# A change to a kernel

A Trainium2 kernel in raw Bass. Each change is traced through the code before it is run; then its result is given, and at the end why.

## The inputs

From the reference program:

~~~python
kernel_name = 'mk_conv_preact_d1_conv_nchw256_r2_ec796a'
_drawn_inputs = setup_inputs
def setup_inputs(seed: int=0):
    np.random.seed(seed)
    _w = jnp.asarray
    def _rec_inputs():
        import jax
        import jax.numpy as jnp
        _gk = jax.random.key(seed)
        x = -0.0002928 + 1 * jax.random.normal(jax.random.fold_in(_gk, 1), (4, 128, 32, 32), jnp.float32)
        return x
    x = _rec_inputs()
    def _L0_conv_setup():
        import jax, jax.numpy as jnp
        import numpy as np
        THRESHOLD = 10.0
        K = 24
        EPS = 1e-09
        BN_EPS = 1e-05
        key = jax.random.key(seed)
        k0, k1, k2, k3 = jax.random.split(key, 4)
        B, C, H, W = (4, 128, 32, 32)
        x = jax.random.normal(k0, (B, C, H, W), jnp.float32)
        fc_w = jax.random.normal(k1, (C, C), jnp.float32) * (1.0 / np.sqrt(C))
        fc_b = jax.random.normal(k2, (C,), jnp.float32) * 0.01
        dist_w = jax.random.normal(k3, (32, C), jnp.float32) * (1.0 / np.sqrt(C))
        bn_gamma = jnp.ones((C,), jnp.float32)
        bn_beta = jnp.zeros((C,), jnp.float32)
        return {'x': x, 'fc_w': fc_w, 'fc_b': fc_b, 'dist_w': dist_w, 'bn_gamma': bn_gamma, 'bn_beta': bn_beta}
    _L0_conv_all = _L0_conv_setup()
    _L0_conv_in = {k: v for k, v in _L0_conv_all.items() if k in ('fc_w', 'fc_b', 'dist_w', 'bn_gamma', 'bn_beta')}
    del _L0_conv_all
    return {'x': x, 'L0_conv_fc_w': _L0_conv_in['fc_w'], 'L0_conv_fc_b': _L0_conv_in['fc_b'], 'L0_conv_dist_w': _L0_conv_in['dist_w'], 'L0_conv_bn_gamma': _L0_conv_in['bn_gamma'], 'L0_conv_bn_beta': _L0_conv_in['bn_beta']}
def setup_inputs(seed=0):
    import zlib
    import numpy as np
    out = dict(_drawn_inputs(seed))
    spreads = {'L0_conv_bn_gamma': (1.0, 0.2), 'L0_conv_bn_beta': (0.0, 0.1)}
    factors = {}
    for name, (base, spread) in spreads.items():
        noise = np.random.default_rng([zlib.crc32(name.encode()), seed]).standard_normal(out[name].shape)
        drawn = base * np.exp(spread * noise) if base else spread * noise
        out[name] = jnp.asarray(drawn.astype(out[name].dtype))
    for name, factor in factors.items():
        out[name] = (out[name] * factor).astype(out[name].dtype)
    return out
~~~

## The kernel

This version passes the check below. Parts that the changes do not touch are left out, as marked.

~~~python
from contextlib import ExitStack
import concourse.bass as bass
from concourse import mybir
from concourse.alu_op_type import AluOpType as ALU
import numpy as np
ACT = mybir.ActivationFunctionType
AX = mybir.AxisListType
F32 = mybir.dt.float32
BF16 = mybir.dt.bfloat16
F32R = mybir.dt.float32r
I32 = mybir.dt.int32
P = 128
B, C, N, E = 4, 128, 1024, 32
TILES = N // P
ALL = B * TILES
HALF = N // 2
TH = TILES // 2
PIECES = 3
T_PIECES = 2
NEAREST = 24
CHUNK = 64
CHUNKS = N // CHUNK
GROUP = 4
GN_EPS, BN_EPS = 1e-5, 1e-5
assert GN_EPS == BN_EPS
KEYS = 10
HS = TILES
HTS = 5
NEAR = 18
SCALE_AT = {TILES + 5: 0, 2 * TILES + 5: 1, 3 * TILES + 3: 2}
THRS = 8
FLAGS = 3
XBUFS = 3
AHEAD = 4
SCALE_STEPS = {1: 4, 2: 4, 3: 3}
EMB_STEPS = {1: 1, 6: 2, 11: 3}
X_MIDDLE = {0: (0, 0), 1: (0, 1), 5: (1, 0), 6: (1, 1), 10: (2, 0), 13: (2, 1), 20: (3, 0), 21: (3, 1)}
X_LOW = {0: (0, 0), 1: (0, 1), 5: (1, 0), 6: (1, 1), 11: (2, 0), 14: (2, 1), 20: (3, 0), 21: (3, 1)}
WIDEN_STEPS = [{7: (0, 1), 8: (2, 3), 9: (4, 5), 11: (6,), 12: (7,)}] * 2 +\
    [{7: (0, 1), 8: (2, 3), 9: (4, 5), 10: (6,), 11: (7,)}, {6: (0, 1), 7: (2, 3)}]
X_STEPS = {3: [(1, 0)], 4: [(1, 1)], 8: [(2, 0)], 9: [(2, 1)], 18: [(3, 0), (3, 1)]}
X_DRAINS = {0: [(0, 0), (0, 1)], 4: [(1, 0)], 5: [(1, 1)], 9: [(2, 0)], 10: [(2, 1)], 18: [(3, 0), (3, 1)]}
T_BLOCKS = HALF // (C + 1)
T_BANKS = -(-TILES // T_BLOCKS)
ROWS = E + 2
SECOND = P // 2
TURN = 3 * E
LAST_IN = -float(np.nextafter(np.float32(100), np.float32(200))) / 2
FIRST_OUT = -float(np.nextafter(np.float32(-2 * LAST_IN), np.float32(200))) / 2
UNDER = P - 0.5
UNDER_BITS = int(np.float32(UNDER).view(np.int32))
STEEP = 2.0 ** 80
KEY_SCALE = float(np.nextafter(np.float32(1), np.float32(0))) * STEEP
SELF_NOISE = 2.0 ** -11
SELF_MOST = 49.0
LOWEST = -3.0e38
HIGHEST = -1.0e-20
C_GROUP, C_IDENT, C_SQ, C_LR = 0, P, 2 * P, 3 * P
C_ONE = C_LR + 4
C_END = C_ONE + 1
def constants():
    c = np.zeros((P, C_END), np.float32)
    c[:, C_GROUP:C_GROUP + P] = np.kron(np.eye(P // GROUP), np.full((GROUP, GROUP), 1.0 / GROUP))
    c[:, C_IDENT:C_IDENT + P] = np.eye(P)
    c[:, C_ONE] = 1.0
    for row in (0, SECOND):
        for copy in (0, SECOND):
            c[row:row + E, C_SQ + copy + E:C_SQ + copy + E + 2] = -0.5
        c[row:row + E, C_LR] = c[row:row + E, C_LR + 2] = 1.0
        c[row + E, C_LR + 1] = c[row + E + 1, C_LR] = 1.0
        c[row + E, C_LR + 2] = c[row + E + 1, C_LR + 3] = 1.0
    return c
def halves():
    return [(h, slice(h * HALF, (h + 1) * HALF)) for h in range(2)]
def build(nc, x, fc_wT, fc_b, dist_wide, gamma, beta, const, norm_rows, inv_rows, out):
    ctx = ExitStack()
    with ctx:
        def sb(name, shape, dt=F32):
            return ctx.enter_context(nc.sbuf_tensor(name, shape, dt))
        def ps(name, shape, dt=F32):
            return ctx.enter_context(nc.psum_tensor(name, shape, dt))
        def sem(name):
            return ctx.enter_context(nc.semaphore(name))
        x_sb = sb("x_sb", [P, B, N])
        xn = sb("xn", [P, B, N])
        y = xn
        cst = sb("cst", [P, C_END])
        wT = sb("wT", [P, C])
        dW = sb("dW", [P, P])
        gb = sb("gb", [P, 2])
        bias = sb("bias", [P, 1])
        ident_b = sb("ident_b", [P, P], BF16)
        gn_stats = sb("gn_stats", [P, B, 2, 6])
        gn_mv = sb("gn_mv", [P, B, 2])
        gn_dm = sb("gn_dm", [P, B])
        gn_q = sb("gn_q", [P, B])
        gn_nm = sb("gn_nm", [P, B])
        gn_sd = sb("gn_sd", [P, B])
        gn_rs = sb("gn_rs", [P, B])
        eps_col = sb("eps_col", [P, 1])
        minus_half = sb("minus_half", [P, 2])
        warm = sb("warm", [P, 1])
        filler = sb("filler", [P, HALF], BF16)
        esq = sb("esq", [P, HALF])
        left = sb("left", [P, 2, N])
        right = sb("right", [P, 2, HALF])
        nsq = sb("nsq", [P, B, TILES])
        vast = sb("vast", [P, TILES])
        noise = sb("noise", [P, B, TILES])
        x32 = sb("x32", [P, N])
        xr32 = sb("xr32", [P, N])
        xp = sb("xp", [P, XBUFS, TILES, PIECES * C + 1], BF16)
        key = sb("key", [P, KEYS, N])
        cand = sb("cand", [P, 2, CHUNKS, 8])
        cwork = sb("cwork", [P, 2, CHUNKS * 8 + 8])
        top = sb("top", [P, THRS, 3, 8])
        bound = sb("bound", [P, THRS])
        marks = sb("marks", [P, THRS], BF16)
        one_b = sb("one_b", [P, 1], BF16)
        most = sb("most", [P, 1])
        least = sb("least", [P, 1])
        work = sb("work", [P, N])
        H = sb("H", [P, HS, N], BF16)
        HT = sb("HT", [P, HTS, TILES, P], BF16)
        wide = sb("wide", [P, 2, TILES, HALF], F32R)
        cs = sb("cs", [P, B, TILES])
        rdv = sb("rdv", [P, B, TILES])
        inv = sb("inv", [P, 2, P])
        rde = sb("rde", [P, TILES])
        t32 = sb("t32", [P, N])
        tp = sb("tp", [P, T_PIECES, N], F32R)
        dvb = sb("dvb", [P, 2, N])
        prod = sb("prod", [P, 2, HALF])
        bn_st = sb("bn_st", [P, B * 2 + 1, 6])
        bn_mv = sb("bn_mv", [P, 2])
        centre = sb("centre", [P, 2])
        bn_s = sb("bn_s", [P, 4])
        pg = ps("pg", [P, 2, HALF])
        pt = ps("pt", [P, T_BANKS, HALF])
        po = ps("po", [P, 2, HALF])
        misc = ps("misc", [P, HALF])
        names = ("const_in d_in w_in x_in0 x_in1 x_in23 out_done setup ones_cols gstat gmean gdm gvar gsd gscale "
                 "xn0_ready xn_ready filled drained po_filled po_drained e_sq n_filled l_made r_made norm_out "
                 "x_hi x_cast x_res x_mid "
                 "x_lo limited signed marked flagged flag_read noise_made key_used h_ready h_used bank_summed t_scaled t_hi "
                 "t_lo widened widened_last gvar_in bn_var rdv_ready turned inv_copied rdv_out dvb_in spread dvb_made o_ready o_used y_ready step slow_step stats_done bn_sd "
                 "bn_affine silu_done summed filler_set").split()
        s = {n: sem("s_" + n) for n in names}
        norm_in = [sem(f"s_norm_in{b}") for b in range(B)]
        ht_in = [sem(f"s_ht_in{i}") for i in range(HTS)]
        def x_cols(b, t, q, wide=C):
            at = q * C + (q > 0)
            return xp[:, b % XBUFS, t, at:at + wide]
        T_GROUPS = [[(0, 3), (3, 1)], [(4, 2), (6, 2)]]
        def flag_at(g, n):
            row = g % FLAGS * (E)
            return misc[row:row + 1, 0:n]
        def least_at(g):
            row = g % FLAGS * (E)
            return least[row:row + 1, 0:1]
        g_sums = [misc, misc, pt[:, 0, :]]
        block = ctx.enter_context(nc.Block())
        first_pairs = [("key", 0, t) for t in range(AHEAD)]
        def pairs_of_step(b, t):
            got = []
            k = b * TILES + t + AHEAD
            if k < ALL:
                got.append(("key", k // TILES, k % TILES))
            if (B - 1, 0) in X_STEPS.get(b * TILES + t, []):
                got.append(("x", B - 1, 0))
            return got
        pair = {f: p for p, f in enumerate(first_pairs + [f for b in range(B) for t in range(TILES)
                                                           for f in pairs_of_step(b, t)])}
        po_pair = {("emb", 0): 0, ("x", 0): 1, ("emb", 1): 2, ("x", 1): 3, ("emb", 2): 4, ("x", 2): 5, ("emb", 3): 6}
        def x_bank(b, h):
            return (po if ("x", b) in po_pair else pg)[:, h, :]
        GATHER = {(b, t): (b - 1, 8) for b in range(1, B - 1) for t in (5, 6, 7)}
        GATHER.update({(2, 0): (0, 8), (B - 1, 3): (1, 8)})
        GATHER.update({(B - 1, 4): (B - 2, 12), (B - 1, 5): (B - 2, 12), (B - 1, 6): (B - 2, 8)})
        GROUPS = [(a, a + 1) for a in range(0, ALL - 6, 2)] + [(a,) for a in range(ALL - 6, ALL)]
        LEAD = {g[0]: i for i, g in enumerate(GROUPS)}
        TAIL_OF = {g[-1]: i for i, g in enumerate(GROUPS)}
        RELEASE = {k: [] for k in range(ALL + 1)}
# ... lines 184 to 190 left out
        SCATTER = {k: [] for k in range(ALL)}
        for a in range(0, ALL - 6, 2):
            step = a + (4 if a >= NEAR else 5)
            SCATTER[step] += [a]
            SCATTER[step if (a + 2) % TILES == 0 else step + 1] += [a + 1]
        SCATTER[ALL - 3] += [ALL - 6]
        SCATTER[ALL - 2] += [ALL - 5]
        SCATTER[ALL - 1] += [ALL - 4]
        WIDEN = {k: [] for k in range(ALL)}
# ... lines 200 to 203 left out
        def parts(b):
            return [(0, HALF), (HALF, 3 * HALF // 2), (3 * HALF // 2, N)] if b == B - 1 else [(0, HALF), (HALF, N)]
        def out_bank(b, i):
            a, z = parts(b)[i]
            return (pt if b == B - 1 else po)[:, i, 0:z - a]
        FIRST = [(0, HALF // 2), (HALF // 2, HALF), (HALF, N)]
        SILUS = [(b, a, z) for b in range(B) for a, z in (FIRST if b == 0 else parts(b) if b == B - 1 else [(0, N)])]
        SUMS = [(b, a, z) for b in range(B) for a, z in (FIRST if b == 0 else parts(b))]
        def silus_before(b, z):
            return 1 + [sb == b and sa < z <= sz for sb, sa, sz in SILUS].index(True)
        @block.sync
        def _(sp):
            sp.dma_start(x_sb[:, 0, 0:HALF], x[0, :, 0:HALF]).then_inc(s["x_in0"], 16)
            sp.dma_start(cst[:, :], const).then_inc(s["const_in"], 16)
            sp.wait_ge(s["x_in0"], 32)
            sp.dma_start(x_sb[:, 1, :], x[1]).then_inc(s["x_in1"], 16)
            sp.dma_start(x_sb[:, 2:B, :], x[2:B].rearrange("b c n -> c b n")).then_inc(s["x_in23"], 16)
            def norms_out(b):
                sp.wait_ge(s["r_made"], b + 1)
                sp.dma_start(norm_rows[b, :].rearrange("(h n) -> h n", h=2),
                             right[E:SECOND + E + 1:SECOND, b % 2, :]).then_inc(s["norm_out"], 16)
            def norms_in(b):
                sp.wait_ge(s["norm_out"], 16 * (b + 1))
                sp.dma_start(nsq[:, b, :], norm_rows[b, :].rearrange("(t p) -> p t", p=P),
                             allow_slow_non_contiguous=True).then_inc(norm_in[b], 16)
            def inverse_out(b):
                sp.wait_ge(s["inv_copied"], b + 1)
                sp.dma_start(inv_rows[b, :].rearrange("(t p) -> t p", p=P), inv[TURN:TURN + TILES, b % 2, :])\
                    .then_inc(s["rdv_out"], 16)
            def inverse_in(b):
                if b > 1:
                    sp.wait_ge(s["o_used"], 2 * (b - 1))
                sp.wait_ge(s["rdv_out"], 16 * (b + 1))
                sp.dma_start(dvb[:, b % 2, :], inv_rows[b:b + 1, :].to_broadcast([P, N])).then_inc(s["dvb_in"], 16)
            def transpose(b, t):
                k = b * TILES + t
                if k >= HTS:
                    sp.wait_ge(s["widened"], k - HTS + 1)
                sp.wait_ge(s["h_ready"], k + 1)
                sp.dma_start_transpose(HT[:, k % HTS, :, :], H[:, k % HS, :]).then_inc(ht_in[k % HTS], 16)
# ... lines 244 to 247 left out
            for b in range(B):
                for t in range(TILES):
# ... lines 250 to 252 left out
                    if b > 0 and t == 3:
                        inverse_in(b - 1)
                    for step, image in EMB_STEPS.items():
                        if image > 1 and b * TILES + t == step - 1:
                            norms_out(image)
                        if image > 1 and b * TILES + t == step:
                            norms_in(image)
            for i, (b, a, z) in enumerate(SUMS):
                sp.wait_ge(s["summed"], i + 1)
                sp.dma_start(out[b, :, a:z], y[:, b, a:z]).then_inc(s["out_done"], 16)
            sp.wait_ge(s["out_done"], 16 * len(SUMS))
        @block.tensor
        def _(pe):
            ident = cst[:, C_IDENT:C_IDENT + P]
            group = cst[:, C_GROUP:C_GROUP + P]
            sqsum = cst[:, C_SQ:C_SQ + P]
            def group_means(k, a, z):
                pe.wait_ge(s["gstat"], k + 1)
                pe.matmul(g_sums[k][:, 0:z - a], group, gn_mv[:, a:z, 0], start=True, stop=True).then_inc(s["gmean"], 1)
            def group_variances(k, a, z):
                pe.wait_ge(s["gdm"], k + 1)
                pe.matmul(g_sums[k][:, B:B + z - a], group, gn_q[:, a:z], start=True, stop=True).then_inc(s["gvar"], 1)
            def bank_free(p, h):
                if p > 0:
                    pe.wait_ge(s["drained"], 2 * (p - 1) + h + 1)
            def po_free(item, h):
                if po_pair[item] > 0:
                    pe.wait_ge(s["po_drained"], 2 * (po_pair[item] - 1) + h + 1)
            def embed(b):
                pe.wait_ge(s["d_in"], 16)
                if b > 0:
                    pe.wait_ge(s["xn_ready"], b)
# ... lines 285 to 293 left out
            def norms(b):
                pe.wait_ge(s["e_sq"], b + 1)
                for h in range(2):
                    for row, half in ((0, h), (SECOND, 1 - h)):
                        rows = slice(row, row + SECOND)
                        src = slice(half * SECOND, half * SECOND + E)
                        mm = pe.matmul(po[rows, h, :], sqsum[src, rows], esq[src, :], start=False, stop=True,
                                       skip_group_check=True)
                    mm.then_inc(s["n_filled"], 1)
            def fill_x(b, h):
                if b == 0:
                    pe.wait_ge(s["w_in"], 16 * 4)
                if ("x", b) in po_pair:
                    po_free(("x", b), h)
                else:
                    bank_free(pair["x", b, 0], h)
                for i in range(TH):
                    n = h * HALF + i * P
                    mm = pe.matmul(x_bank(b, h)[:, i * C:(i + 1) * C], xn[:, b, n:n + P], wT[:, :], start=True, stop=True,
                                   skip_group_check=True)
                mm.then_inc(s["po_filled" if ("x", b) in po_pair else "filled"], 1)
            def fill_key(b, t):
                p = pair["key", b, t]
                if t == 0:
                    pe.wait_ge(s["r_made"], b + 1)
                    pe.wait_ge(s["l_made"], 2 * b + 2)
                for h in range(2):
                    bank_free(p, h)
                    rows = slice(h * SECOND, (h + 1) * SECOND)
                    at = (t * P + h * HALF) % N
                    pe.matmul(pg[:, h, :], left[rows, b % 2, at:at + P], right[rows, b % 2, :],
                              start=True, stop=True).then_inc(s["filled"], 1)
            def flag(k):
                if k not in TAIL_OF:
                    return
                i = TAIL_OF[k]
                n = len(GROUPS[i])
                pe.wait_ge(s["marked"], i + 1)
                if i >= FLAGS:
                    pe.wait_ge(s["flag_read"], i - FLAGS + 1)
                a = GROUPS[i][0] % THRS
                pe.matmul(flag_at(i, n), one_b[:, :], marks[:, a:a + n], start=True, stop=True,
                          skip_group_check=True).then_inc(s["flagged"], 1)
            def scatter(k):
                b, t = divmod(k, TILES)
                if t == 0:
                    pe.wait_ge(s["x_lo"], 2 * (b + 1))
                    if b == 0:
                        pe.wait_ge(s["ones_cols"], 1)
                        pe.wait_ge(s["gvar_in"], 1)
                    if b > 0:
# ... lines 345 to 379 left out
            def turn_inverse(b):
                pe.wait_ge(s["rdv_ready"], b + 1)
                if b > 0:
                    pe.wait_ge(s["inv_copied"], b)
                pe.matmul(misc[TURN:TURN + TILES, 2 * TILES:2 * TILES + P], rdv[:, b, :], ident, start=True, stop=True,
                          skip_group_check=True).then_inc(s["turned"], 1)
            def spread_inverse(b):
                pe.wait_ge(s["rdv_ready"], b + 1)
                for h in range(2):
                    pe.wait_ge(s["drained"], 2 * (len(pair) - 1) + h + 1)
                    for i in range(TH):
                        t = h * TH + i
                        mm = pe.matmul(pg[:, h, i * P:(i + 1) * P], rdv[:, b, t:t + 1].to_broadcast([P, P]), ident,
                                       start=True, stop=True, skip_group_check=True)
                    mm.then_inc(s["spread"], 1)
            def keep_busy(n):
                for i in range(n):
                    pe.matmul(pt[:, 1, :], filler[:, 0:P], filler[:, :], start=True, stop=True,
                              skip_group_check=True)
            pe.wait_ge(s["filler_set"], 1)
            keep_busy(12)
            pe.wait_ge(s["const_in"], 16)
            group_means(0, 0, 1)
            keep_busy(2)
            group_variances(0, 0, 1)
            keep_busy(4)
            embed(0)
            norms(0)
            group_means(1, 1, 2)
            keep_busy(3)
            fill_key(0, 0)
            group_variances(1, 1, 2)
            fill_key(0, 1)
            fill_key(0, 2)
            fill_key(0, 3)
            for h in range(2):
                fill_x(0, h)
            group_means(2, 2, B)
            keep_busy(3)
            for b in range(B):
                for t in range(TILES):
                    k = b * TILES + t
                    if k + AHEAD < ALL:
                        fill_key((k + AHEAD) // TILES, (k + AHEAD) % TILES)
                    early = k >= ALL - 3
                    if early:
                        flag(k - 1)
                    for kk in SCATTER[k]:
                        scatter(kk)
                    if k in EMB_STEPS:
                        embed(EMB_STEPS[k])
                    if k - 1 in EMB_STEPS:
                        norms(EMB_STEPS[k - 1])
                    for bb, h in X_STEPS.get(k, []):
                        fill_x(bb, h)
                    if k == 1:
                        group_variances(2, 2, B)
                    if b > 0 and t == SCALE_STEPS[b]:
                        turn_inverse(b - 1)
                    if (b, t) in GATHER:
                        gather(*GATHER[b, t])
                    if k > 0 and not early:
                        flag(k - 1)
            flag(ALL - 1)
            scatter(ALL - 3)
            scatter(ALL - 2)
            scatter(ALL - 1)
            spread_inverse(B - 1)
            gather(B - 1, len(parts(B - 1)) * T_PIECES * TILES)
        @block.scalar
        def _(act):
            act.dma_start(x_sb[:, 0, HALF:N], x[0, :, HALF:N]).then_inc(s["x_in0"], 16)
            act.dma_start(dW[:, :], dist_wide).then_inc(s["d_in"], 16)
            act.dma_start(wT[:, :], fc_wT).then_inc(s["w_in"], 16)
            act.dma_start(bias[:, :], fc_b).then_inc(s["w_in"], 16)
            act.dma_start(gb[:, 0:1], gamma).then_inc(s["w_in"], 16)
            act.dma_start(gb[:, 1:2], beta).then_inc(s["w_in"], 16)
            act.wait_ge(s["setup"], 1)
            act.activation(warm[:, :], eps_col[:, :], ACT.Sqrt)
            def group_sd(k, a, z):
                act.wait_ge(s["gvar"], k + 1)
                act.activation(gn_sd[:, a:z], g_sums[k][:, B:B + z - a], ACT.Sqrt, bias=eps_col[:, :]).then_inc(s["gsd"], 1)
            def squares(b):
                act.wait_ge(s["po_filled"], 2 * po_pair["emb", b] + 1)
                act.activation(esq[:, :], po[:, 0, :], ACT.Square).then_inc(s["e_sq"], 1)
            def copy_left(b, h):
                act.wait_ge(s["n_filled"], 2 * b + h + 1)
                act.activation(left[:, b % 2, h * HALF:(h + 1) * HALF], po[:, h, :], ACT.Identity,
                               scale=cst[:, C_LR:C_LR + 1], bias=cst[:, C_LR + 1:C_LR + 2]).then_inc(s["l_made"], 1)
            def copy_right(b):
                if b > 1:
                    act.wait_ge(s["norm_out"], 16 * (b - 1))
                act.activation(right[:, b % 2, :], po[:, 0, :], ACT.Identity, scale=cst[:, C_LR + 2:C_LR + 3],
                               bias=cst[:, C_LR + 3:C_LR + 4]).then_inc(s["r_made"], 1)
            def operands(b, h):
                copy_left(b, h)
                if h == 0:
                    copy_right(b)
                    act.wait_ge(s["r_made"], b + 1)
                act.wait_ge(s["l_made"], 2 * b + h + 1)
                act.sem_inc(s["po_drained"], 1)
            def first_operands():
                copy_left(0, 1)
                act.wait_ge(s["r_made"], 1)
                copy_left(0, 0)
                act.wait_ge(s["l_made"], 2)
                for h in range(2):
                    act.sem_inc(s["po_drained"], 1)
            def drain_x(b, h):
                cols = slice(h * HALF, (h + 1) * HALF)
                if ("x", b) in po_pair:
                    act.wait_ge(s["po_filled"], 2 * po_pair["x", b] + h + 1)
                else:
                    act.wait_ge(s["filled"], 2 * pair["x", b, 0] + h + 1)
                if b > 0:
                    act.wait_ge(s["x_lo"], 2 * (b - 1) + h + 1)
                act.activation(x32[:, cols], x_bank(b, h), ACT.Copy).then_inc(s["x_hi"], 1)
                act.wait_ge(s["x_hi"], 2 * b + h + 1)
                act.sem_inc(s["po_drained" if ("x", b) in po_pair else "drained"], 1)
            def drain_key(b, t):
                p = pair["key", b, t]
                k = b * TILES + t
                for h, cols in halves():
                    act.wait_ge(s["filled"], 2 * p + h + 1)
                    if h == 0 and k >= KEYS:
                        act.wait_ge(s["key_used"], k - KEYS + 1)
                    act.activation(key[:, k % KEYS, cols], pg[:, h, :], ACT.Copy).then_inc(s["drained"], 1)
            def adjacency(k):
                b, t = divmod(k, TILES)
                act.wait_ge(s["limited"], k + 1)
                if k >= HS:
                    act.wait_ge(s["h_used"], k - HS + 1)
                    act.wait_ge(ht_in[(k - HS) % HTS], 16 * ((k - HS) // HTS + 1))
                act.activation(H[:, k % HS, :], key[:, k % KEYS, :], ACT.Sigmoid, scale=KEY_SCALE,
                               bias=bound[:, k % THRS:k % THRS + 1], accum_out=cs[:, b, t:t + 1]).then_inc(s["signed"], 1)
            def mark(k):
                if k not in TAIL_OF:
# ... lines 517 to 521 left out
                if g[0] == 0:
                    act.wait_ge(s["setup"], 5)
                if k >= THRS:
                    act.wait_ge(s["flagged"], [k - THRS in g for g in GROUPS].index(True) + 1)
                act.activation(marks[:, at:at + len(g)], cs[:, b, t:t + len(g)], ACT.Sigmoid, scale=-STEEP,
                               bias=most[:, :]).then_inc(s["marked"], 1)
            def t_high(b):
                if b > 0:
                    act.wait_ge(s["o_ready"], 2 * b)
                for h, cols in halves():
                    act.wait_ge(s["t_scaled"], 2 * b + h + 1)
                    act.activation(tp[:, 0, cols], t32[:, cols], ACT.Copy).then_inc(s["t_hi"], 1)
            def copy_inverse(b):
                if b > 1:
                    act.wait_ge(s["rdv_out"], 16 * (b - 1))
                act.wait_ge(s["turned"], b + 1)
                act.activation(inv[TURN:TURN + TILES, b % 2, :], misc[TURN:TURN + TILES, 2 * TILES:2 * TILES + P], ACT.Copy)\
                    .then_inc(s["inv_copied"], 1)
            def widen_last():
                act.wait_ge(ht_in[(ALL - 1) % HTS], 16 * ((ALL - 1) // HTS + 1))
                act.activation(wide[:, 1, TH:TILES, HALF - P:HALF], HT[:, (ALL - 1) % HTS, TH:TILES, :], ACT.Copy)\
                    .then_inc(s["widened_last"], 1)
            def spread_copy(b):
                for h, cols in halves():
                    act.wait_ge(s["spread"], h + 1)
                    act.activation(dvb[:, b % 2, cols], pg[:, h, :], ACT.Copy).then_inc(s["dvb_made"], 1)
            group_sd(0, 0, 1)
            squares(0)
            first_operands()
            drain_key(0, 0)
            group_sd(1, 1, 2)
            drain_key(0, 1)
            drain_key(0, 2)
            act.activation(warm[:, :], eps_col[:, :], ACT.Sigmoid)
            drain_key(0, 3)
            for b in range(B):
                for t in range(TILES):
                    k = b * TILES + t
                    if k > 0:
                        adjacency(k - 1)
                        mark(k - 1)
                    if b > 0 and t == SCALE_STEPS[b] + 1:
                        t_high(b - 1)
                    if k - 2 in EMB_STEPS:
                        operands(EMB_STEPS[k - 2], 1)
                    if b > 0 and t == SCALE_STEPS[b] + 1:
                        copy_inverse(b - 1)
                    if k + AHEAD < ALL:
                        drain_key((k + AHEAD) // TILES, (k + AHEAD) % TILES)
                    if k in EMB_STEPS:
                        squares(EMB_STEPS[k])
                    if k - 1 in EMB_STEPS:
                        operands(EMB_STEPS[k - 1], 0)
                    for bb, h in X_DRAINS.get(k, []):
                        drain_x(bb, h)
            adjacency(ALL - 1)
            mark(ALL - 1)
            t_high(B - 1)
            widen_last()
            spread_copy(B - 1)
            act.activation(warm[:, :], eps_col[:, :], ACT.Silu)
            act.wait_ge(s["bn_affine"], 2)
            for b, a, z in SILUS:
                act.activation(y[:, b, a:z], y[:, b, a:z], ACT.Silu, scale=bn_s[:, 2:3],
                               bias=bn_s[:, 3:4]).then_inc(s["silu_done"], 1)
        @block.gpsimd
        def _(pool):
            pool.memset(filler[:, :], 1.0).then_inc(s["filler_set"], 1)
            pool.memset(eps_col[:, :], GN_EPS).then_inc(s["setup"], 1)
            pool.memset(minus_half[:, :], -0.5).then_inc(s["setup"], 1)
            pool.memset(one_b[:, :], 1.0).then_inc(s["setup"], 1)
            pool.memset(cwork[:, 1, CHUNKS * 8:CHUNKS * 8 + 8], LAST_IN).then_inc(s["setup"], 1)
            pool.memset(most[:, :], (NEAREST + 0.5) * STEEP).then_inc(s["setup"], 1)
            def normalise(b):
                pool.tensor_scalar(xn[:, b, :], x_sb[:, b, :], gn_nm[:, b:b + 1], gn_rs[:, b:b + 1],
                                   ALU.add, ALU.mult).then_inc(s["xn_ready"], 1)
            def x_tiles(a, h):
                return a[:, h * HALF:(h + 1) * HALF].rearrange("p (t c) -> p t c", c=C)
            def x_piece(b, h, q):
                return x_cols(b, slice(h * TH, (h + 1) * TH), q)
            def x_middle(b, h):
                pool.wait_ge(s["x_hi"], 2 * b + h + 1)
                if b >= XBUFS:
                    pool.wait_ge(s["h_used"], TILES * (b - XBUFS + 1))
                pool.tensor_copy(x_piece(b, h, 0), x_tiles(x32, h)).then_inc(s["x_cast"], 1)
                pool.wait_ge(s["x_cast"], 2 * b + h + 1)
                pool.tensor_tensor(x_tiles(xr32, h), x_tiles(x32, h), x_piece(b, h, 0), ALU.subtract)\
                    .then_inc(s["x_res"], 1)
                pool.wait_ge(s["x_res"], 2 * b + h + 1)
                pool.tensor_copy(x_piece(b, h, 1), x_tiles(xr32, h)).then_inc(s["x_mid"], 1)
            def x_low(b, h):
                pool.wait_ge(s["x_mid"], 2 * b + h + 1)
                pool.tensor_tensor(x_piece(b, h, 2), x_tiles(xr32, h), x_piece(b, h, 1), ALU.subtract)\
                    .then_inc(s["x_lo"], 1)
            def t_low(b):
                for h, cols in halves():
                    pool.wait_ge(s["t_hi"], 2 * b + h + 1)
                    pool.tensor_tensor(tp[:, 1, cols], t32[:, cols], tp[:, 0, cols].bitcast(F32), ALU.subtract)\
                        .then_inc(s["t_lo"], 1)
            def widen(k):
                b, t = divmod(k, TILES)
                pool.wait_ge(ht_in[k % HTS], 16 * (k // HTS + 1))
                if b > 0 and t % TH == 0:
                    pool.wait_ge(s["o_ready"], 2 * (b - 1) + t // TH + 1)
                pool.tensor_copy(wide[:, t // TH, :, t % TH * P:(t % TH + 1) * P], HT[:, k % HTS, :, :]).then_inc(s["widened"], 1)
            def widen_last():
                pool.wait_ge(ht_in[(ALL - 1) % HTS], 16 * ((ALL - 1) // HTS + 1))
                pool.tensor_copy(wide[:, 1, 0:TH, HALF - P:HALF], HT[:, (ALL - 1) % HTS, 0:TH, :]).then_inc(s["widened_last"], 1)
            def residual(b, h):
                pool.wait_ge(s["o_used"], 2 * b + h + 1)
                pool.tensor_tensor(y[:, b, h * HALF:(h + 1) * HALF], prod[:, h, :], xn[:, b, h * HALF:(h + 1) * HALF],
                                   ALU.add).then_inc(s["y_ready"], 1)
            def group_inverse():
                pool.wait_ge(s["gvar_in"], 1)
                pool.wait_ge(s["setup"], 2)
                pool.tensor_tensor(gn_rs[:, 2:B], gn_sd[:, 2:B], minus_half[:, :], ALU.pow).then_inc(s["gscale"], 1)
            def self_noise(b):
                pool.wait_ge(norm_in[b], 16)
                if b > 0:
                    pool.wait_ge(s["noise_made"], 3 * b)
                pool.tensor_scalar(vast[:, :], nsq[:, b, :], -SELF_MOST / SELF_NOISE, LOWEST, ALU.is_lt, ALU.mult)\
                    .then_inc(s["noise_made"], 1)
                pool.tensor_scalar(noise[:, b, :], nsq[:, b, :], SELF_NOISE, HIGHEST, ALU.mult, ALU.min)\
                    .then_inc(s["noise_made"], 1)
                pool.wait_ge(s["noise_made"], 3 * b + 2)
                pool.tensor_tensor(noise[:, b, :], noise[:, b, :], vast[:, :], ALU.add).then_inc(s["noise_made"], 1)
            self_noise(0)
            pool.wait_ge(s["gscale"], 2)
            pool.wait_ge(s["x_in1"], 16)
            normalise(1)
            pool.wait_ge(s["const_in"], 16)
            pool.tensor_copy(ident_b[:, :], cst[:, C_IDENT:C_IDENT + P]).then_inc(s["setup"], 1)
            for b in range(B):
                for t in range(TILES):
                    k = b * TILES + t
                    if k in X_MIDDLE:
                        x_middle(*X_MIDDLE[k])
                    if k in X_LOW:
                        x_low(*X_LOW[k])
                    if k == 3:
                        group_inverse()
                        pool.wait_ge(s["gscale"], 3)
                        pool.wait_ge(s["x_in23"], 16)
                        normalise(2)
                    if k == 7:
                        normalise(3)
                    if t == TILES - 2 and b + 1 < B:
                        self_noise(b + 1)
                    if b > 0 and t == SCALE_STEPS[b] + 1:
                        t_low(b - 1)
                    for kk in WIDEN[k]:
                        widen(kk)
                    if b > 1 and t in (5, 6):
                        residual(b - 2, t - 5)
            widen(ALL - 2)
            for h in range(2):
                residual(B - 2, h)
            widen_last()
            pool.wait_ge(s["bn_var"], 1)
            pool.tensor_tensor(bn_s[:, 1:2], bn_s[:, 0:1], minus_half[:, 0:1], ALU.pow).then_inc(s["bn_sd"], 1)
        @block.vector
        def _(dve):
            chain = [0]
            def signal(ins):
                chain[0] += 1
                ins.then_inc(s["step"], 1)
                return chain[0]
            def link(ins):
                dve.wait_ge(s["step"], signal(ins))
            def group_stats(a, z):
                for b in range(a, z):
                    for h in range(2):
                        ins = dve.bn_stats(gn_stats[:, b, h, :], x_sb[:, b, h * HALF:(h + 1) * HALF])
                return signal(ins)
            def group_moments(a, z):
                for b in range(a, z):
                    ins = dve.bn_aggr(gn_mv[:, b, :], gn_stats[:, b, :, :])
                ins.then_inc(s["gstat"], 1)
            def group_scale(k, a, z):
                dve.wait_ge(s["gmean"], k + 1)
                moved = signal(dve.tensor_tensor(gn_dm[:, a:z], gn_mv[:, a:z, 0], g_sums[k][:, 0:z - a], ALU.subtract))
                signal(dve.tensor_scalar(gn_nm[:, a:z], g_sums[k][:, 0:z - a], -1.0, None, ALU.mult))
                dve.wait_ge(s["step"], moved)
                for b in range(a, z):
                    ins = dve.scalar_tensor_tensor(gn_q[:, b:b + 1], gn_dm[:, b:b + 1], gn_dm[:, b:b + 1],
                                                   gn_mv[:, b:b + 1, 1], ALU.mult, ALU.add)
                ins.then_inc(s["gdm"], 1)
            def group_inverse(k, a, z):
                dve.wait_ge(s["gsd"], k + 1)
                dve.reciprocal(gn_rs[:, a:z], gn_sd[:, a:z]).then_inc(s["gscale"], 1)
            def candidates(k, chunks):
                if 0 in chunks:
                    dve.wait_ge(s["drained"], 2 * pair["key", k // TILES, k % TILES] + (1 if k == 0 else 2))
                for c in chunks:
                    if k == 0 and c == CHUNKS // 2:
                        dve.wait_ge(s["drained"], 2 * pair["key", 0, 0] + 2)
                    ins = dve.max(cand[:, k % 2, c, :], key[:, k % KEYS, c * CHUNK:(c + 1) * CHUNK])
                if CHUNKS - 1 in chunks:
                    signal(ins)
            def search(k):
                def ahead(first, end):
                    if k + 1 < ALL:
                        candidates(k + 1, range(first, end))
                src = cand[:, k % 2, :, :].rearrange("p c e -> p (c e)")
                if k == 0:
                    dve.wait_ge(s["setup"], 4)
                dve.wait_ge(s["step"], chain[0])
                for r in range(2):
                    found = signal(dve.max(top[:, k % THRS, r, :], src))
                    ahead(4 * r, 4 * r + 2)
                    dve.wait_ge(s["step"], found)
                    replaced = signal(dve.match_replace(cwork[:, r, 0:CHUNKS * 8], top[:, k % THRS, r, :], src, 2 * FIRST_OUT))
                    ahead(4 * r + 2, 4 * r + 4)
                    dve.wait_ge(s["step"], replaced)
                    src = cwork[:, r, 0:CHUNKS * 8]
                found = signal(dve.max(top[:, k % THRS, 2, :], cwork[:, 1, :]))
                ahead(8, 10)
                dve.wait_ge(s["step"], found)
                limit(k)
                if k in SCALE_AT:
                    scale_t(SCALE_AT[k])
                for g in RELEASE[k]:
                    read_flag(g)
                ahead(10, CHUNKS)
            def limit(k):
                b, t = divmod(k, TILES)
                if t == 0:
                    dve.wait_ge(s["noise_made"], 3 * (b + 1))
                if k >= THRS:
                    dve.wait_ge(s["signed"], k - THRS + 1)
                dve.tensor_scalar(bound[:, k % THRS:k % THRS + 1], top[:, k % THRS, 2, 7:8], noise[:, b, t:t + 1], -STEEP,
                                  ALU.min, ALU.mult).then_inc(s["limited"], 1)
            def read_flag(g):
                i = LEAD[g[0]]
                dve.wait_ge(s["flagged"], i + 1)
                if len(g) == 2:
                    both = flag_at(i, 2)
                    ins = dve.tensor_scalar(least_at(i), both[:, 0:1], both[:, 1:2], None, ALU.min)
                else:
                    ins = dve.tensor_copy(least_at(i), flag_at(i, 1))
                ins.then_inc(s["flag_read"], 1)
            def release(g):
                i = LEAD[g[0]]
                dve.wait_ge(s["flag_read"], i + 1)
                under = dve.value_load(least_at(i).bitcast(I32))
                with dve.If(under < UNDER_BITS):
                    for k in g:
                        pick(k)
                with dve.Else():
                    dve.nop()
                dve.sem_inc(s["h_ready"], len(g))
                dve.sem_inc(s["key_used"], len(g))
            def pick(k):
# ... lines 775 to 777 left out
                def then(ins):
                    steps[0] += 1
                    ins.then_inc(s["slow_step"], 1)
                    dve.wait_ge(s["slow_step"], steps[0])
                then(dve.tensor_scalar(keyc, keyc, 0.0, FIRST_OUT, ALU.min, ALU.max))
                src = keyc
                for r in range(3):
                    then(dve.max(top[:, k % THRS, r, :], src))
                    then(dve.match_replace(work[:, :], top[:, k % THRS, r, :], src, FIRST_OUT))
                    src = work[:, :]
                then(dve.tensor_tensor(H[:, k % HS, :], keyc, work[:, :], ALU.is_gt))
                blk = H[:, k % HS, t * P:(t + 1) * P]
                then(dve.tensor_tensor(blk, blk, ident_b[:, :], ALU.max))
                then(dve.tensor_reduce(cs[:, b, t:t + 1], H[:, k % HS, :], AX.X, ALU.add))
                dve.sem_clear(s["slow_step"])
            def inverse_de(first, end):
                for bank in range(first // T_BLOCKS, -(-end // T_BLOCKS)):
                    n = min(T_BLOCKS, TILES - bank * T_BLOCKS)
                    ins = dve.reciprocal(rde[:, bank * T_BLOCKS:bank * T_BLOCKS + n], pt[:, bank, C:n * (C + 1):C + 1])
                link(ins)
            def scale_blocks(j, n):
                blocks = pt[:, j // T_BLOCKS, j % T_BLOCKS * (C + 1):(j % T_BLOCKS + n) * (C + 1)]
                return dve.tensor_tensor(t32[:, j * C:(j + n) * C].rearrange("p (j c) -> p j c", c=C),
                                         blocks.rearrange("p (j c) -> p j c", c=C + 1)[:, :, 0:C],
                                         rde[:, j:j + n].unsqueeze(2).to_broadcast([P, n, C]), ALU.mult)
            def scale_t(b):
                if b > 0:
# ... lines 805 to 817 left out
            def split_last_t(b):
                for h, cols in halves():
                    dve.wait_ge(s["t_hi"], 2 * b + h + 1)
                    dve.tensor_tensor(tp[:, 1, cols], t32[:, cols], tp[:, 0, cols].bitcast(F32), ALU.subtract)\
                        .then_inc(s["t_lo"], 1)
            def invert_dv(b):
                dve.reciprocal(rdv[:, b, :], cs[:, b, :]).then_inc(s["rdv_ready"], 1)
            def out_part(b, i):
                a, z = parts(b)[i]
                dve.wait_ge(s["o_ready"], 2 * b + i + 1)
                if b > 0:
                    dve.wait_ge(s["y_ready"], 2 * (b - 1) + a // HALF + 1)
                if b < B - 1:
                    dve.wait_ge(s["dvb_in"], 16 * (b + 1))
                else:
                    dve.wait_ge(s["dvb_made"], a // HALF + 1)
                dve.tensor_tensor(prod[:, a // HALF, a % HALF:a % HALF + z - a],
                                  out_bank(b, i), dvb[:, b % 2, a:z], ALU.mult)\
                    .then_inc(s["o_used"], 1)
            def y_stats(b, h):
                dve.wait_ge(s["y_ready"], 2 * b + h + 1)
                return dve.bn_stats(bn_st[:, 2 * b + h, :], y[:, b, h * HALF:(h + 1) * HALF])
            dve.memset(xp[:, :, :, C:C + 1], 1.0).then_inc(s["ones_cols"], 1)
            dve.wait_ge(s["x_in0"], 32)
            dve.wait_ge(s["step"], group_stats(0, 1))
            group_moments(0, 1)
            group_scale(0, 0, 1)
            group_inverse(0, 0, 1)
            dve.wait_ge(s["gscale"], 1)
            for h, cols in halves():
                dve.tensor_scalar(xn[:, 0, cols], x_sb[:, 0, cols], gn_nm[:, 0:1], gn_rs[:, 0:1], ALU.add, ALU.mult)\
                    .then_inc(s["xn0_ready"], 1)
            dve.wait_ge(s["x_in1"], 16)
            dve.wait_ge(s["step"], group_stats(1, 2))
            group_moments(1, 2)
            dve.wait_ge(s["n_filled"], 1)
            dve.tensor_scalar(right[:, 0, :], po[:, 0, :], cst[:, C_LR + 2:C_LR + 3], cst[:, C_LR + 3:C_LR + 4],
                              ALU.mult, ALU.add).then_inc(s["r_made"], 1)
            group_scale(1, 1, 2)
            dve.wait_ge(s["x_in23"], 16)
            group_stats(2, 3)
            candidates(0, range(CHUNKS))
            group_inverse(1, 1, 2)
            dve.wait_ge(s["step"], group_stats(3, B))
            group_moments(2, B)
            for b in range(B):
                for t in range(TILES):
                    k = b * TILES + t
                    search(k)
                    if k == 0:
                        group_scale(2, 2, B)
                    if k == 2:
                        dve.wait_ge(s["gvar"], 3)
                        dve.tensor_scalar(gn_sd[:, 2:B], g_sums[2][:, B:B + 2], GN_EPS, None, ALU.add).then_inc(s["gvar_in"], 1)
                    for g in RELEASE[k]:
                        release(g)
                    if b > 0 and t == SCALE_STEPS[b] - 1:
                        invert_dv(b - 1)
                    if b > 1 and t == 2:
                        out_part(b - 2, 0)
                    if b > 1 and t == (4 if b == B - 1 else 3):
                        out_part(b - 2, 1)
            for g in RELEASE[ALL]:
                read_flag(g)
                release(g)
            invert_dv(B - 1)
            out_part(B - 2, 0)
            scale_t(B - 1)
            split_last_t(B - 1)
            out_part(B - 2, 1)
            for b in range(B - 1):
                for h in range(2):
                    y_stats(b, h)
            for i, (a, z) in enumerate(parts(B - 1)):
                out_part(B - 1, i)
                dve.wait_ge(s["o_used"], 2 * (B - 1) + i + 1)
                link(dve.tensor_tensor(y[:, B - 1, a:z], prod[:, a // HALF, a % HALF:a % HALF + z - a],
                                       xn[:, B - 1, a:z], ALU.add))
                ins = dve.bn_stats(bn_st[:, 2 * (B - 1) + i, :], y[:, B - 1, a:z])
            link(ins)
            dve.bn_aggr(bn_mv[:, :], bn_st[:, :, :]).then_inc(s["stats_done"], 1)
            dve.wait_ge(s["w_in"], 16 * 4)
            dve.wait_ge(s["stats_done"], 1)
            dve.tensor_scalar(bn_s[:, 0:1], bn_mv[:, 1:2], BN_EPS, None, ALU.add).then_inc(s["bn_var"], 1)
            link(dve.tensor_tensor(centre[:, 0:1], bn_mv[:, 0:1], bias[:, :], ALU.add))
            link(dve.tensor_tensor(centre[:, 1:2], bias[:, :], centre[:, 0:1], ALU.subtract))
            link(dve.tensor_tensor(centre[:, 0:1], centre[:, 1:2], gb[:, 0:1], ALU.mult))
            dve.wait_ge(s["bn_sd"], 1)
            dve.tensor_tensor(bn_s[:, 2:3], bn_s[:, 1:2], gb[:, 0:1], ALU.mult).then_inc(s["bn_affine"], 1)
            dve.scalar_tensor_tensor(bn_s[:, 3:4], centre[:, 0:1], bn_s[:, 1:2], gb[:, 1:2], ALU.mult, ALU.add)\
                .then_inc(s["bn_affine"], 1)
            for b, a, z in SUMS:
                dve.wait_ge(s["silu_done"], silus_before(b, z))
                dve.tensor_tensor(y[:, b, a:z], y[:, b, a:z], x_sb[:, b, a:z], ALU.add).then_inc(s["summed"], 1)
def kernel(x, L0_conv_fc_w, L0_conv_fc_b, L0_conv_dist_w, L0_conv_bn_gamma, L0_conv_bn_beta):
    import concourse.bacc as bacc
# ... lines 914 to 927 left out
    args = [nc.dram_tensor(k, a.shape, mybir.dt.from_np(a.dtype), kind="ExternalInput").ap()
            for k, a in arrays.items()]
    out = nc.dram_tensor("out", (B, C, N), F32, kind="ExternalOutput").ap()
    norm_rows = nc.dram_tensor("norm_rows", (B, N), F32, kind="Internal").ap()
    inv_rows = nc.dram_tensor("inv_rows", (B, N), F32, kind="Internal").ap()
# ... lines 933 to 936 left out
~~~

## The check

Each version is built for the chip and then run in the instruction-level simulator with its race detector on. The run must end, and the outputs must be finite and agree with the reference within bounds. A version can fail by a data race, a semaphore race, a deadlock, NaN or inf, wrong values, a read of memory that it has not written, or a refusal by the build. The simulator fills memory that was never written with NaN and refuses most reads of bytes that still belong to an earlier tile.

## Change 1, to the kernel above

~~~diff
--- before.py
+++ after.py
@@ -92,6 +92,8 @@
         ident_b = sb("ident_b", [P, P], BF16)
         gn_stats = sb("gn_stats", [P, B, 2, 6])
         gn_mv = sb("gn_mv", [P, B, 2])
+        own_sum = sb("own_sum", [P, 2])
+        own_nm = sb("own_nm", [P, 1])
         gn_dm = sb("gn_dm", [P, B])
         gn_q = sb("gn_q", [P, B])
         gn_nm = sb("gn_nm", [P, B])
@@ -139,7 +141,7 @@
         pt = ps("pt", [P, T_BANKS, HALF])
         po = ps("po", [P, 2, HALF])
         misc = ps("misc", [P, HALF])
-        names = ("const_in d_in w_in x_in0 x_in1 x_in23 out_done setup ones_cols gstat gmean gdm gvar gsd gscale "
+        names = ("const_in d_in w_in x_in0 x_in1 x_in23 out_done setup ones_cols gstat own_stat own_sum gmean gdm gvar gsd gscale "
                  "xn0_ready xn_ready filled drained po_filled po_drained e_sq n_filled l_made r_made norm_out "
                  "x_hi x_cast x_res x_mid "
                  "x_lo limited signed marked flagged flag_read noise_made key_used h_ready h_used bank_summed t_scaled t_hi "
@@ -414,8 +416,6 @@
             fill_key(0, 3)
             for h in range(2):
                 fill_x(0, h)
-            group_means(2, 2, B)
-            keep_busy(3)
             for b in range(B):
                 for t in range(TILES):
                     k = b * TILES + t
@@ -433,6 +433,9 @@
                     for bb, h in X_STEPS.get(k, []):
                         fill_x(bb, h)
                     if k == 1:
+                        pe.wait_ge(s["own_stat"], 3)
+                        group_means(2, 2, B)
+                    if k == 2:
                         group_variances(2, 2, B)
                     if b > 0 and t == SCALE_STEPS[b]:
                         turn_inverse(b - 1)
@@ -554,6 +557,8 @@
             drain_key(0, 2)
             act.activation(warm[:, :], eps_col[:, :], ACT.Sigmoid)
             drain_key(0, 3)
+            act.wait_ge(s["x_in23"], 16)
+            act.activation(work[:, :], x_sb[:, B - 1, :], ACT.Copy, accum_out=own_sum[:, 0:1]).then_inc(s["own_sum"], 1)
             for b in range(B):
                 for t in range(TILES):
                     k = b * TILES + t
@@ -568,6 +573,11 @@
                         copy_inverse(b - 1)
                     if k + AHEAD < ALL:
                         drain_key((k + AHEAD) // TILES, (k + AHEAD) % TILES)
+                    if k == 0:
+                        act.wait_ge(s["own_stat"], 1)
+                        act.wait_ge(s["own_sum"], 1)
+                        act.activation(work[:, :], x_sb[:, B - 1, :], ACT.Square, bias=own_nm[:, :],
+                                       accum_out=own_sum[:, 1:2]).then_inc(s["own_sum"], 1)
                     if k in EMB_STEPS:
                         squares(EMB_STEPS[k])
                     if k - 1 in EMB_STEPS:
@@ -645,12 +655,21 @@
                     .then_inc(s["noise_made"], 1)
                 pool.wait_ge(s["noise_made"], 3 * b + 2)
                 pool.tensor_tensor(noise[:, b, :], noise[:, b, :], vast[:, :], ALU.add).then_inc(s["noise_made"], 1)
+            def own_mean(b):
+                pool.wait_ge(s["own_sum"], 1)
+                pool.tensor_scalar(own_nm[:, :], own_sum[:, 0:1], -1.0 / N, None, ALU.mult).then_inc(s["own_stat"], 1)
+                pool.tensor_scalar(gn_mv[:, b, 0:1], own_sum[:, 0:1], 1.0 / N, None, ALU.mult).then_inc(s["own_stat"], 1)
+            def own_variance(b):
+                pool.wait_ge(s["own_sum"], 2)
+                pool.tensor_scalar(gn_mv[:, b, 1:2], own_sum[:, 1:2], 1.0 / N, None, ALU.mult).then_inc(s["own_stat"], 1)
             self_noise(0)
             pool.wait_ge(s["gscale"], 2)
             pool.wait_ge(s["x_in1"], 16)
             normalise(1)
             pool.wait_ge(s["const_in"], 16)
             pool.tensor_copy(ident_b[:, :], cst[:, C_IDENT:C_IDENT + P]).then_inc(s["setup"], 1)
+            own_mean(B - 1)
+            own_variance(B - 1)
             for b in range(B):
                 for t in range(TILES):
                     k = b * TILES + t
@@ -658,7 +677,7 @@
                         x_middle(*X_MIDDLE[k])
                     if k in X_LOW:
                         x_low(*X_LOW[k])
-                    if k == 3:
+                    if k == 4:
                         group_inverse()
                         pool.wait_ge(s["gscale"], 3)
                         pool.wait_ge(s["x_in23"], 16)
@@ -858,15 +877,14 @@
             group_stats(2, 3)
             candidates(0, range(CHUNKS))
             group_inverse(1, 1, 2)
-            dve.wait_ge(s["step"], group_stats(3, B))
-            group_moments(2, B)
+            group_moments(2, 3)
             for b in range(B):
                 for t in range(TILES):
                     k = b * TILES + t
                     search(k)
-                    if k == 0:
+                    if k == 2:
                         group_scale(2, 2, B)
-                    if k == 2:
+                    if k == 3:
                         dve.wait_ge(s["gvar"], 3)
                         dve.tensor_scalar(gn_sd[:, 2:B], g_sums[2][:, B:B + 2], GN_EPS, None, ALU.add).then_inc(s["gvar_in"], 1)
                     for g in RELEASE[k]:
~~~

### Trace

1. Hunks in order.
- Two new SBUF tensors, `own_sum` [128,2] and `own_nm` [128,1].
- Two new semaphores, `own_stat` and `own_sum`.
- PE: `group_means(2, 2, B)` and `keep_busy(3)` leave the prologue.
- PE: at k=1, wait `own_stat>=3`, then `group_means(2,2,B)`; `group_variances(2,2,B)` moves to k=2. Both write `pt[:,0,:]`.
- ACT prologue: wait `x_in23`, Copy of `x_sb[:,3,:]` into `work`, accumulator into `own_sum[:,0:1]`.
- ACT k=0: Square with bias `own_nm` into `work`, accumulator into `own_sum[:,1:2]`.
- Pool: `own_mean` and `own_variance` write `own_nm` and `gn_mv[:,3,:]`.
- Pool: `group_inverse` and `normalise(2)` move from k=3 to k=4.
- DVE: `dve.wait_ge(s["step"], group_stats(3, B))` is removed; `group_moments(2, B)` becomes `group_moments(2, 3)`; `group_scale(2,..)` moves to k=2, the `gvar_in` add to k=3.

2. The removed DVE line held two things: the statistics of image 3 and a wait on `step`. In the passing code the `step` counts run as follows: `group_stats(0,1)` 1, `group_scale(0)` 2 and 3, `group_stats(1,2)` 4, `group_scale(1)` 5 and 6, `group_stats(2,3)` 7, `candidates(0)` 8, `group_stats(3,B)` 9. The value 7 returned by `group_stats(2, 3)` is discarded, so the wait for 9 was the one covering the `bn_stats` writes of `gn_stats[:,2]` ahead of `bn_aggr`.

3. Does another wait cover them now? The DVE stream after `group_stats(2, 3)` is:
- sixteen `dve.max`, waiting `drained>=1`, then `drained>=2` at c=8;
- `group_inverse(1,1,2)`, waiting `gsd>=2`;
- `dve.bn_aggr(gn_mv[:, 2, :], gn_stats[:, 2, :, :])`.

No `step` wait appears. The last one issued was `step>=5` inside `group_scale(1)`, before the writes. The next is `step>=8` in `search(0)`, after the read.

4. Could a cross-engine wait carry the order?
- `drained` 1 and 2 come from `drain_key(0,0)`, which follows `fill_key(0,0)`. That waits `r_made>=1` (the DVE `tensor_scalar` into `right`) and `l_made>=2`. The first precedes `group_stats(2,3)`, and the second, from ACT, does not depend on it.
- `gsd>=2` comes from `group_sd(1)`, after `gvar>=2`, after `gdm>=2`, which is incremented in `group_scale(1)`. That also precedes `group_stats(2,3)`.
- `x_in23` is waited before the writes.

No chain passes through increment 7 or anything later on DVE. The write of `gn_stats[:,2]` and its read by `bn_aggr` have only queue order between them.

5. Is queue order enough? The Trainium skill, "VectorE: DVE Perf Modes", states that the drain after a DVE op is not a visibility fence and that the compiler treats a same-engine read-after-write as needing a semaphore. It also reports that one intervening op removed the staleness in its measurement, and seventeen ops intervene here, so silicon would likely read fresh data. The detector asks what orders the accesses. The other two statistics-to-moments pairs each carry `dve.wait_ge(s["step"], group_stats(..))`; this one now carries nothing. The gap exists on every schedule and falls in the DVE prologue.

6. `own_sum` and `own_stat`. ACT Copy gives `own_sum`=1. Pool's `own_mean` waits 1, then increments `own_stat` twice. ACT waits `own_stat>=1` for `own_nm`. Both increments come from Pool and the `own_nm` instruction is first in its stream. The Square then gives `own_sum`=2, and `own_variance` gives `own_stat`=3. The WAW on `work` between Copy and Square is closed by `act.wait_ge(s["own_sum"], 1)`. A residual semaphore doubt remains only if Pool's second increment could land first; the Trainium skill does not say that it can.

7. Readers of `gn_mv[:,3]`. PE waits `own_stat>=3` and `gstat>=3` before `group_means(2)`. DVE `group_scale(2)` waits `gmean>=3`, which follows from both, so Pool's writes are ordered before its reads. Pool writes `gn_mv[:,3,:]` while DVE writes `gn_mv[:,2,:]`: disjoint bytes. `gstat` still reaches 3.

8. Values. Copy accumulates Σx; `own_nm` is −Σx/1024; Square computes Σ(x−mean)², scaled by 1/1024. That is the population variance `bn_aggr` supplied. The operands are SBUF fp32, legal for ACT and Pool. Whether the accumulator is reset between instructions is not printed; the `accum_out` form equals that of `adjacency`.

9. `work` shared with `pick`. `pick` runs only inside `release(g)`, after `flagged`, after `marked`. The first mark is `mark(1)` at ACT k=2, behind the Square at k=0 in queue order. ACT itself never waits `own_sum>=2`. PE does, through `own_stat>=3` at k=1, and `flag(1)` is issued at PE k=2. So `flagged>=1` implies the Square finished, and that wait closes the overlap.

10. Deadlock in the first trips.
- ACT Copy needs `x_in23`; SP issues that DMA before any compute wait.
- Pool `own_mean` follows `self_noise(0)`, `gscale>=2` and `normalise(1)`, none of which depend on the ACT loop.
- ACT k=0: `drain_key(0,4)` needs `fill_key(0,4)` at PE k=0, behind `fill_x(0,·)`, which needs `po_drained` 1 and 2 from `first_operands`. Then the Square, then `drain_x(0,·)`.
- PE k=1: `fill_key(0,5)` needs `drained` from key (0,4); `embed(1)` needs `po_drained` 3 and 4 from `drain_x(0)`; then `own_stat>=3`. All are reachable.
- PE k=2: `group_variances` needs `gdm>=3` from DVE after `search(2)`. Those searches need keys 0 to 3, `setup`, `noise_made>=3`. A release of group (0,1) inside them would need `flag(1)`, which PE issues after `group_variances`. RELEASE is filled in lines left out; `SCATTER` puts tile 0 at step 5, which suggests a later release but does not establish it.
- ACT `mark(1)` waits `setup>=5`, met before `own_mean`.

No cycle shows in the printed lines.

11. Later consumers. DVE k=3 waits `gvar>=3` and increments `gvar_in`. Pool k=4 waits it, gives `gscale`=3 and `xn_ready`=2; `embed(2)` at PE k=6 waits that. `scatter(0)` at PE k=5 waits `gvar_in>=1` before reusing `pt`, and `x_lo>=2` from Pool k=1. `normalise(3)` at k=7 follows the `gscale>=3` wait. `normalise(2)` reads `gn_nm[:,2]`, written in `group_scale(2)` at `step` values DVE waits past in `search(3)` before `gvar_in`.

12. PSUM `pt` bank 0. DVE reads columns 0:2 in `group_scale(2)`; PE writes 4:6 after `gdm>=3`, which is incremented by a later DVE instruction, the same arrangement as for groups 0 and 1. The `gn_nm` read has no explicit wait before `gdm`, unchanged from before. `keep_busy` uses bank 1, and dropping three calls removes no waits.

13. Space: 12 bytes per partition before padding and two semaphores; no sum is needed. The bodies of embed, gather, kernel, mark, pick, scale_t and scatter are partly left out and are not guessed at.

14. Weighing. The unordered read of `gn_stats[:,2]` by `bn_aggr` (steps 2 to 5) is present on every schedule and is met before the main loop. A cycle through an early release (step 10) is only possible, and later. The `own_stat>=1` doubt is weak. A pass would require the detector to accept DVE queue order across intervening instructions. The forecast is a data race on `gn_stats`.

Verdict before the run: it fails with a data race (chance of passing: 27 in 100).

### Result

The version failed with a data race.

~~~text
RaceCondition: Single-core race (core 0)
READ(gn_stats) without proper synchronization with prior op WRITE(gn_stats) which is DVE instruction #18, but this READ is only synchronized with DVE instructions through #17.
Prior Instruction I-2225 : DVE BNStats wait:S[s_x_in23]>=16 out=[dt.float32@gn_stats_set+24:[[48, 128], [1, 6]]] in=[dt.float32@x_sb_set+2048:[[4096, 128], [1, 512]]] 
Current Instruction I-2247 : DVE BNStatsAggregate out=[dt.float32@gn_mv_set+4:[[8, 128], [1, 2]]] in=[dt.float32@gn_stats_set+24:[[48, 128], [1, 12]]]  update:S[s_gstat]++1
~~~

## Trying a fix

Steps 2 to 5 found this fault: DVE #18 is the `bn_stats` write at element 24 of `gn_stats`, image 2's first half, and I-2247 is the `bn_aggr` of `group_moments(2, 3)`. The removed wait for `step` 9 covered it; a wait reaching at least count 7 must return before that read.

~~~diff
--- before.py
+++ after.py
@@ -878,4 +878,5 @@
             candidates(0, range(CHUNKS))
             group_inverse(1, 1, 2)
+            dve.wait_ge(s["step"], chain[0])
             group_moments(2, 3)
             for b in range(B):
~~~

At that point `chain[0]` is 8: 7 marks the second `bn_stats` of image 2 and 8 the last `max` of `candidates(0)`. Both increments are already issued on DVE, so the wait can complete and covers both writes, without restoring image 3's statistics there. No later count changes. Left-out `RELEASE` lines could still hide a cycle at k=2, and the two `own_stat` increments remain a weak semaphore doubt; both look unlikely. Chance of passing: 82 in 100.

The patched version passed the check.

The run confirms that `dve.wait_ge(s["step"], chain[0])` cures the fault; the patched version was not run on a chip. The change stays whole. The wait asks for 8 where 7 would do, so `bn_aggr` also waits for the last `max` of `candidates(0)`. The other two statistics calls already have their waits, so no further place needs mending. The run met neither doubt that the forecast left open.

## Why change 1 failed

For the check, a DVE read must be tied to an earlier DVE write of the same bytes by a semaphore wait, direct or through another engine, or by an explicit drain; DVE queue order alone does not count. The message shows this: it counts the read as synchronized only through DVE #17, the instruction that the wait for `gsd>=2` reaches. Before the change, the wait on image 3's later count protected image 2's statistics too, though their own count was discarded.

The Trainium skill, "VectorE: DVE Perf Modes", reports that one intervening DVE op removed the stale read, so likely only the checker objects (not run on a chip).

The trace in hindsight. The forecast before the run was right. Steps 2 to 4 decided it; the `step` counts 1 to 9 and the seventeen intervening ops recount correctly.

Step 12 says "dropping three calls"; one call, `keep_busy(3)`, was dropped, which issued three matmuls.

Step 10 rested partly on left-out lines: the filling of `RELEASE`, and the `po_drained` waits of `embed`. The patched version keeps those lines and the wait for `own_stat>=1`, so in the simulator neither the release cycle of step 10 nor the doubt of step 6 is a fault. Step 5's remark on silicon was not run.

To carry over. When a change removes a call wrapped in a wait on an engine's running counter, list every earlier write on that engine whose count was discarded and relied on that wait, and find, ahead of each such write's first read or overwrite, an explicit drain of that engine or a wait that reaches that write's count or something ordered after it. A wait that merely stands between the two, as `gsd>=2` does here, is not enough.
